# A change to a kernel

A Trainium2 kernel in raw Bass. Each change is traced through the code before it is run; then its result is given, and at the end why.

## The inputs

From the reference program:

~~~python
kernel_name = 'mk_prb_d1_jaxref_r8_60b734'
~~~

The reference program's inputs, by name, type and shape:

~~~text
L0_attn_hidden_states: float32 [1, 1024, 512]
L0_attn_q_a_w: float32 [512, 192]
L0_attn_q_a_norm_w: float32 [192]
L0_attn_q_b_w: float32 [192, 6144]
L0_attn_kv_a_w: float32 [512, 128]
L0_attn_kv_a_norm_w: float32 [64]
L0_attn_kv_b_w: float32 [64, 8192]
L0_attn_o_w: float32 [4096, 512]
L0_attn_idx_wq_w: float32 [512, 2048]
L0_attn_idx_wk_w: float32 [512, 128]
L0_attn_idx_weights_w: float32 [512, 16]
L0_ffn_router_w: float32 [8, 512]
L0_ffn_router_b: float32 [8]
L0_ffn_A: float32 [8, 16, 512]
L0_ffn_Bm: float32 [8, 512, 16]
~~~

## The kernel

This version passes the check below. Parts that the changes do not touch are left out, as marked.

~~~python
from contextlib import ExitStack
import numpy as np
import concourse.bass as bass
from concourse import mybir
F32 = mybir.dt.float32
F16 = mybir.dt.float16
ALU = mybir.AluOpType
ACT = mybir.ActivationFunctionType
AX = mybir.AxisListType
P = 128
S, HID = 1024, 512
NT = S // P
KT = HID // P
H, NOPE, ROPE, VD = 32, 128, 64, 128
NP = H // 2
QR, KVR = 192, 64
IH, ID, TOPK = 16, 128, 128
E, R = 8, 16
EPS = 1e-5
SCALING = 8.0 / R
C_Q, C_KV, C_IW, C_R, C_H = 0, QR, QR + KVR + ROPE, QR + KVR + ROPE + IH, QR + KVR + ROPE + IH + E
CW = C_H + E * R
# ... lines 23 to 25 left out
X_S, W_S, IQ_S, QL_S, WQ_S, Q_S, K_S = 64.0, 128.0, 32.0, 32.0, 64.0, 16.0, 16.0
PR_S, O_S, WVO_S, HW_S, B_S = 1024.0, 16.0, 256.0, 32.0, 128.0
OUT_S = O_S * WVO_S
assert HW_S * B_S == OUT_S
ORDER = [7, 0, 6, 1, 5, 2, 4, 3]
GROUPS = [[7, 6], [5, 4], [3, 2, 1]]
CH = 512
ARENA = 15040
def block_kernel(nc, x, wcat, wik, wiq, qbT, wkT, wvT, qpe, ow, bm, qnorm, kvnorm, rbias,
                 cosq, sinq, cosk, sink, ident_d, causal_d, out):
    with ExitStack() as ctx:
        def sb(name, shape, dt=F32):
            return ctx.enter_context(nc.sbuf_tensor(name, shape, dt))
        def sem(name):
            return ctx.enter_context(nc.semaphore(name))
        big = sb("big", [P, 2, NP, S], F16)
        iq = big[:, :, 0:IH, :]
        w1hi = sb("w1hi", [P, NP, 256], F16)
        w1lo = sb("w1lo", [P, NP, 256], F16)
        w2s = sb("w2s", [P, NP, 256], F16)
# ... lines 46 to 49 left out
        keyT = sb("keyT", [P, 2, 2, S], F16)
        val = sb("val", [P, 2, NT, KVR], F16)
        qlT = sb("qlT", [P, 4, S], F16)
        hwT = sb("hwT", [P, 2, S], F16)
        bmp = sb("bmp", [P, 2, HID], F16)
        ikT = sb("ikT", [P, 2, S], F16)
        ident = sb("ident", [P, P])
# ... lines 57 to 59 left out
        arena = sb("arena", [P, ARENA])
        def view(at, n, dt=F32):
            words = n if dt == F32 else n // 2
            assert at + words <= ARENA
            v = arena[:, at:at + words]
            return v if dt == F32 else v.bitcast(dt)
        half0 = big[:, 0, :, :].rearrange("p a b -> p (a b)")
        half1 = big[:, 1, :, :].rearrange("p a b -> p (a b)")
        x_sb = half0[:, 0:2 * NT * HID].bitcast(F32).rearrange("p (t d) -> p t d", t=NT)
        xn = half0[:, 8192:8192 + 4 * HID].bitcast(F32).rearrange("p (u d) -> p u d", u=2)
        wc = half1[:, 0:2 * KT * CW].bitcast(F32).rearrange("p (k n) -> p k n", k=KT)
        wcp = half1[:, 2 * KT * CW:4 * KT * CW].rearrange("p (s k n) -> p s k n", s=2, k=KT)
        wk32 = half1[:, 4 * KT * CW:4 * KT * CW + 2 * KT * ID].bitcast(F32).rearrange("p (k n) -> p k n", k=KT)
        bm32 = half1[:, 4 * KT * CW + 2 * KT * ID:4 * KT * CW + 2 * KT * ID + 2 * HID].bitcast(F32)
# ... lines 74 to 78 left out
        kc = view(o + 2048, NT * 192).rearrange("p (t n) -> p t n", t=NT)
        tmp = view(o + 2048 + 1536, NT * QR).rearrange("p (t n) -> p t n", t=NT)
        o += 2048 + 1536 + 1536
        sqd = kc[:, 0, :]
        wq32 = view(o, 2 * HID).rearrange("p (u k n) -> p u k n", u=2, k=KT)
        wqp = view(o + 1024, 4 * HID, F16).rearrange("p (u s k n) -> p u s k n", u=2, s=2, k=KT)
        wikp = keyT[:, 0, 0, :].rearrange("p (s k n) -> p s k n", s=2, k=KT)
        relu_b = view(o, 2 * S).rearrange("p (u n) -> p u n", u=2)
# ... lines 87 to 93 stand in the diff
        raw = view(4096, S)
        swp = view(4096 + S, S)
        rt = view(6144, S)
        pr = view(7168, 4 * S).rearrange("p (u k) -> p u k", u=4)
        pT = view(11264, 4 * S, F16).rearrange("p (u s k) -> p u s k", u=2, s=2)
        op = view(13312, NT * P).rearrange("p (k r) -> p k r", k=NT)
        xr = view(0, 2 * HID).rearrange("p (u n) -> p u n", u=2)
# ... lines 101 to 108 left out
        st = small[:, 0:NT * 6].rearrange("p (t n) -> p t n", t=NT)
        mv = small[:, 48:64].rearrange("p (t n) -> p t n", t=NT)
        ve = small[:, 64:72]
        sd = small[:, 72:80]
        rstd = small[:, 80:88]
# ... lines 114 to 125 left out
        rinv = small[:, 380:388]
        eps_t = small[:, 400:401]
        gwork = sb("gwork", [P, NT, 16])
        grep = sb("grep", [P, NT, 8])
# ... lines 130 to 143 stand in the diff
        pj_mm = sem("pj_mm"); pj_done = sem("pj_done")
        bar = sem("bar")
        wik_lo = sem("wik_lo")
        ik_mm = sem("ik_mm"); ik_hi = sem("ik_hi"); ik_lo = sem("ik_lo")
        ld_wq = [sem("ld_wq0"), sem("ld_wq1")]
        wq_sc = sem("wq_sc"); wq_hi = sem("wq_hi"); wq_lo = sem("wq_lo")
        iq_mm = sem("iq_mm"); iq_hi = sem("iq_hi"); iq_lo = sem("iq_lo")
        idx_init = sem("idx_init"); idx_mm = sem("idx_mm"); relu_done = sem("relu_done"); acc_done = sem("acc_done")
        tk_max = sem("tk_max"); tk_rep = sem("tk_rep"); mask_done = sem("mask_done")
        nrm = sem("nrm"); sq_done = sem("sq_done"); n_sqrt = sem("n_sqrt"); g_exp = sem("g_exp"); g_sub = sem("g_sub")
        tr_mm = sem("tr_mm"); tr_hi = sem("tr_hi"); tr_lo = sem("tr_lo"); v_hi = sem("v_hi")
        kc_done = sem("kc_done"); qn_done = sem("qn_done"); hw_done = sem("hw_done")
        ld_qw = [sem("ld_qw0"), sem("ld_qw1")]
        qw_mm = sem("qw_mm"); qw_hi = sem("qw_hi"); qw_lo = sem("qw_lo")
        s_mm = sem("s_mm"); max_done = sem("max_done"); exp_done = sem("exp_done")
        t_mm = sem("t_mm"); p_hi = sem("p_hi"); p_lo = sem("p_lo"); av_mm = sem("av_mm")
        ri_done = sem("ri_done"); o_done = sem("o_done")
        ot_mm = sem("ot_mm"); ot_hi = sem("ot_hi"); ot_lo = sem("ot_lo")
        qp_mm = sem("qp_mm"); qa_mm = sem("qa_mm"); raw_done = sem("raw_done"); qa_hi = sem("qa_hi"); qa_lo = sem("qa_lo")
        sw_done = sem("sw_done"); rot = sem("rot"); q_rot = sem("q_rot"); rope_h = sem("rope_h")
        ld_ow = [sem("ld_ow0"), sem("ld_ow1")]; vo_st = [sem("vo_st0"), sem("vo_st1")]; ld_vo = sem("ld_vo")
        rsn_done = sem("rsn_done"); pool_n = sem("pool_n"); eps_ok = sem("eps_ok"); gw_done = sem("gw_done")
        vo_mm = sem("vo_mm"); vo_hi = sem("vo_hi"); vo_lo = sem("vo_lo")
# ... lines 167 to 169 left out
        def wait_alone(eng, semaphore, value):
            if eng not in stood:
                stood[eng] = sem(f"stood{len(stood)}")
            eng.wait_ge(semaphore, value).then_inc(stood[eng], 1)
        block = ctx.enter_context(nc.Block())
        ds = bass.ds
        def barrier(eng, n):
            eng.drain().then_inc(bar, 1)
            eng.wait_ge(bar, 5 * n)
# ... lines 179 to 189 left out
        for s_ in range(16):
            RING += [("T", s_, c) for c in range(NCH[s_ % 8])]
            RING += [("Q", Q_AT[s_])] if s_ in Q_AT else []
            RING += [("O", O_AT[s_])] if s_ in O_AT else []
        RING_AT = {use: n for n, use in enumerate(RING)}
        USES = len(RING)
# ... lines 196 to 210 stand in the diff
            sp.dma_start(rbs, rbias).then_inc(ld_c, 16)
            sp.dma_start(ck, cosk.rearrange("(t p) j -> p t j", p=P)).then_inc(ld_c, 16)
            sp.dma_start(sk, sink.rearrange("(t p) j -> p t j", p=P)).then_inc(ld_c, 16)
            sp.dma_start(bm32, bm).then_inc(ld_c, 16)
            sp.dma_start(cq[:], cosq).then_inc(ld_cq, 16)
            sp.dma_start(sq[:], sinq).then_inc(ld_cq, 16)
            barrier(sp, 1)
# ... lines 218 to 237 left out
                             qpe[:, :, ds(2 * p, 2), :]).then_inc(ld_qw[u], 16)
            load_qw(0, 0, True)
            load_qw(1, 1, True)
# ... lines 241 to 246 stand in the diff
                if not first:
                    wait_alone(sp, vo_mm, p - 1)
                sp.dma_start(ow_s[:, u], ow_v[:, ds(2 * p, 2), :]).then_inc(ld_ow[u], 16)
                sp.dma_start(wv_s[:, u], wvT[:, ds(2 * p, 2), :]).then_inc(ld_ow[u], 16)
            def store_vo(p, u):
# ... lines 252 to 259 stand in the diff
                load_ow(2 * i + 1, 1, False)
                store_vo(2 * i - 1, 1)
# ... lines 262 to 274 stand in the diff
                wait_alone(sp, vo_st[u], 16 * NP // 2)
            wait_alone(sp, qa_mm, 2 * NP)
            for j, w_ in enumerate((w1hi, w1lo, w2s)):
                sp.dma_start(w_[:].rearrange("p (a b) n -> p a (b n)", b=4),
                             wvo_d[4 * j:4 * j + 4].rearrange("a p n -> p a n")).then_inc(ld_vo, 16)
            wait_alone(sp, rot, 3 * NP)
# ... lines 281 to 283 left out
            barrier(sp, 3)
# ... lines 285 to 299 left out
            store(NT - 1, 1)
            for u in range(2):
                wait_alone(sp, stored[u], 16 * NT // 2)
# ... lines 303 to 309 stand in the diff
                    pe.wait_ge(xlo_done, t - 1)
                for k in range(KT):
                    last = nc.tensor.transpose(psT[u][:, k * P:(k + 1) * P], xn[:, u, k * P:(k + 1) * P], ident[:])
                last.then_inc(xT_done, 1)
            def rows_proj(t, u, first):
                pe.wait_ge(xlo_done, t + 1)
                if not first:
                    pe.wait_ge(pj_done, t - 1)
                ins = 0
                for k in range(KT):
                    for a, b in ((0, 0), (0, 1), (1, 0)):
                        last = mm(psS[u][:, 0:CW], xnT[:, a, k, ds(t * P, P)], wcp[:, b, k, :],
# ... lines 322 to 337 stand in the diff
                for k in range(KT):
                    for a, b in ((0, 0), (0, 1), (1, 0)):
                        last = mm(dst, w[:, a, k, :], xnT[:, b, k, c * CH:(c + 1) * CH],
                                  start=ins == 0, stop=ins == 3 * KT - 1)
                        ins += 1
                last.then_inc(semaphore, 1)
# ... lines 344 to 350 left out
            def idx_head(t, n, bank, job, back):
                kw = P * (t + 1)
                if back:
                    pe.wait_ge(relu_done, job - back + 1)
                for a, b in ((0, 0), (0, 1), (1, 0)):
                    for c in range(0, kw, CH):
                        w = min(CH, kw - c)
                        last = mm(bank[:, c:c + w], iq[:, a, n, t * P:(t + 1) * P], ikT[:, b, c:c + w],
# ... lines 359 to 383 left out
            def qw_pair(p, u, first):
# ... lines 385 to 387 left out
                for h in range(2):
                    for k in range(2):
                        last = mm(psT[u][:, 128 * k + 64 * (1 - h):128 * k + 64 * (2 - h)],
                                  qb_s[:, u, h, 128 * k:128 * (k + 1)], wk_s[:, u, h, :], start=True, stop=True)
                last.then_inc(qw_mm, 1)
            def third_idx(n, u, first):
                for g_, t in enumerate(GROUPS[2]):
                    bank = (psS[0][:, 0:CH], psS[1][:, 0:CH], psS[0][:, CH:S])[g_]
# ... lines 396 to 403 left out
            for src, ready in ((qn[:, :, 0:P], qn_done), (qn[:, :, P:2 * P], qn_done),
# ... lines 405 to 407 left out
                for c in range(2):
                    if job >= 2:
                        pe.wait_ge(tr_lo, job - 1)
                    else:
                        pe.wait_ge(qw_lo, 4 * NP)
                    for j in range(4):
# ... lines 414 to 419 stand in the diff
                if not first:
                    pe.wait_ge(vo_lo, p - 1)
                for h in range(2):
                    last = mm(psT[u][64 * h:64 * (h + 1), :], wv_s[:, u, h, :], ow_s[:, u, h, :], start=True, stop=True)
                last.then_inc(vo_mm, 1)
            for u in range(2):
                vo_pair(u, u, True)
# ... lines 427 to 432 stand in the diff
                while m >= 0 and ((RING[m][0] == "O" and first) or (RING[m][0] == "Q" and last_pair)):
                    m -= 3
                if m < 0 and first:
# ... lines 436 to 438 left out
                what, at, *c = RING[m]
                if what == "T":
                    pe.wait_ge(p_lo, chunks_before(2 * p + at // 8, at % 8) + c[0] + 1)
                elif what == "O":
                    pe.wait_ge(ot_lo, 2 * p + at - 1)
                elif at < 2:
# ... lines 445 to 473 stand in the diff
                    pe.wait_ge(o_done, head)
                dst = psO[:, k * KVR:(k + 1) * KVR]
                for j in range(NB[k]):
                    for n, (a, b) in enumerate(((0, 0), (0, 1), (1, 0))):
                        last = mm(dst, pT[:, k % 2, a, j * P:(j + 1) * P], val[:, b, j, :],
                                  start=j == 0 and n == 0, stop=j == NB[k] - 1 and n == 2)
                last.then_inc(av_mm, 1)
            def out_T(bank, p, c):
                pe.wait_ge(o_done, 2 * p + 2)
                for j in range(4):
                    last = nc.tensor.transpose(bank[:, j * P:(j + 1) * P], op[:, ORDER.index(4 * c + j), :], ident[:])
                last.then_inc(ot_mm, 1)
            def pair(p, v, first, last_pair):
                for n, (what, at, *c) in enumerate(RING):
                    if what == "T":
                        h, k = at // 8, at % 8
                        if c[0] == 0:
                            if at:
                                step_end(p, v, at - 1, first, last_pair)
                            pe.wait_ge(exp_done, 16 * p + at + 1)
                        wait_bank(p, n, first, last_pair)
                        for j in range(4 * c[0], min(4 * c[0] + 4, NB[k])):
                            last = nc.tensor.transpose(psT[n % 3][:, (j % 4) * P:(j % 4 + 1) * P],
                                                       pr[:, k % 4, j * P:(j + 1) * P], ident[:])
# ... lines 498 to 504 stand in the diff
                step_end(p, v, 15, first, last_pair)
            def step_end(p, v, s, first, last_pair):
                if s + AHEAD < 16:
                    scores(p, v, s + AHEAD, False)
                elif not last_pair:
                    scores(p + 1, 1 - v, s + AHEAD - 16, False)
                if s:
# ... lines 512 to 523 stand in the diff
                pair(2 * i + 1, 1, False, False)
                pair(2 * i + 2, 0, False, False)
            pair(NP - 1, 1, False, True)
            values(H - 1, 7)
            for c in range(2):
                pe.wait_ge(p_lo, H * CPH)
                out_T(psT[c], NP - 1, c)
            barrier(pe, 3)
            pe.wait_ge(ld_vo, 80)
            def final(t, u, first):
# ... lines 534 to 539 left out
                for a, b in ((0, 0), (0, 1), (1, 0)):
                    last = mm(psS[u][:, 0:CH], hwT[:, a, rows_], bmp[:, b, :], start=False, stop=(a, b) == (1, 0))
                last.then_inc(fin_mm, 1)
            final(0, 0, True)
            final(1, 1, True)
            with pe.Fori(1, NT // 2) as i:
                final(2 * i, 0, False)
                final(2 * i + 1, 1, False)
        @block.scalar
# ... lines 549 to 574 stand in the diff
                act.wait_ge(ik_mm, c + 1)
                copy(ikT[:, 0, c * CH:(c + 1) * CH], psT[c][:], sc).then_inc(ik_hi, 1)
            rsc = IH ** -0.5 * ID ** -0.5 / (IQ_S * IQ_S)
            def iq_hi_(n, q, u, c):
                act.wait_ge(iq_mm, q + 1)
                copy(iq[:, 0, n, c * CH:(c + 1) * CH], psT[u][:], sc).then_inc(iq_hi, 1)
            def relu_head(dst, bank, t, job, back):
                kw = P * (t + 1)
                act.wait_ge(idx_mm, job + 1)
                if back:
                    act.wait_ge(acc_done, job - back + 1)
                nc.scalar.activation(dst[:, 0:kw], bank[:, 0:kw], ACT.Relu, scale=rsc).then_inc(relu_done, 1)
# ... lines 587 to 605 left out
            nc.scalar.activation(sdn[:, 0], ssq[:, 0], ACT.Sqrt, bias=eps_t, scale=1.0 / QR).then_inc(n_sqrt, 1)
            nc.scalar.activation(sdn[:, 1], ssq[:, 1], ACT.Sqrt, bias=eps_t, scale=1.0 / KVR).then_inc(n_sqrt, 1)
# ... lines 608 to 615 left out
            def third_relu(n, u, first):
                for g_, t in enumerate(GROUPS[2]):
                    bank = (psS[0][:, 0:CH], psS[1][:, 0:CH], psS[0][:, CH:S])[g_]
                    dst = (relu_b[:, 0, 0:CH], relu_b[:, 1, 0:CH], relu_b[:, 0, CH:S])[g_]
                    relu_head(dst, bank, t, 3 * n + (4 * IH + g_), 0 if first and u == 0 else 3)
                act.wait_ge(qw_mm, n + 1)
                copy(w1hi[:, n, 128:256], psT[u][:, 0:128], WQ_S).then_inc(qw_hi, 1)
                copy(w2s[:, n, 128:256], psT[u][:, 128:256], WQ_S).then_inc(qw_hi, 1)
                copy(w1hi[:, n, 0:128], pe_s[:, u, 0, :], WQ_S).then_inc(qw_hi, 1)
# ... lines 625 to 631 stand in the diff
                for u in range(2):
                    third_relu(2 * i + u, u, False)
            copy(val[:, 0], kc[:, :, KVR:2 * KVR], K_S).then_inc(v_hi, 1)
            for job, (dst, s) in enumerate(((qlT[:, 0], QL_S), (qlT[:, 2], QL_S), (keyT[:, 0, 0], K_S),
                                            (keyT[:, 0, 1], K_S), (hwT[:, 0], HW_S * SCALING))):
# ... lines 637 to 653 stand in the diff
                if j < 2:
# ... lines 655 to 665 stand in the diff
                act.wait_ge(max_done, 16 * p + s + 1)
                nc.scalar.activation(pr[:, k % 4, 0:kw], pr[:, k % 4, 0:kw], ACT.Exp, bias=nmax[:, k % 4:k % 4 + 1],
                                     scale=-1.0, accum_out=rsum[:, h, k:k + 1]).then_inc(exp_done, 1)
            def p_hi_chunk(bank, p, s, c, fresh):
# ... lines 670 to 674 left out
                copy(pT[:, k % 2, 0, c * CH:c * CH + w], bank[:, 0:w], PR_S).then_inc(p_hi, 1)
            def ot_evac(bank, p, c):
                act.wait_ge(ot_mm, 2 * p + c + 1)
                copy(big[:, 0, p, c * CH:(c + 1) * CH], bank[:], O_S / (PR_S * K_S)).then_inc(ot_hi, 1)
            def pair(p, v, first, last_pair):
                for n, (what, at, *c) in enumerate(RING):
                    if what == "T":
                        p_hi_chunk(psT[n % 3], p, at, c[0], first and at < 2)
                        if c[0] == NCH[at % 8] - 1:
                            if at + AHEAD - 1 < 16:
                                exp_step(p, at + AHEAD - 1)
# ... lines 686 to 696 stand in the diff
            with act.Fori(0, NP // 2 - 1) as i:
                pair(2 * i + 1, 1, False, False)
                pair(2 * i + 2, 0, False, False)
            pair(NP - 1, 1, False, True)
            for c in range(2):
                ot_evac(psT[c], NP - 1, c)
            barrier(act, 3)
        @block.vector
        def _(dve):
            v = nc.vector
            count = {}
            def link(ins, s=nrm):
                count[s] = count.get(s, 0) + 1
                ins.then_inc(s, 1)
# ... lines 711 to 734 stand in the diff
                v.tensor_scalar(xn[:, u, :], x_sb[:, t, :], mv[:, t, 0:1], rstd[:, ds(t, 1)],
                                ALU.subtract, ALU.mult).then_inc(xn_done, 1)
            def rows_lo(t, u):
# ... lines 738 to 751 stand in the diff
                dve.wait_ge(ik_hi, c + 1)
                low(ikT[:, 1, c * CH:(c + 1) * CH], psT[c][:], sc, ikT[:, 0, c * CH:(c + 1) * CH]).then_inc(ik_lo, 1)
            dve.wait_ge(idx_init, 2)
            def iq_lo_(n, q, u, c):
                dve.wait_ge(iq_hi, q + 1)
                cs = slice(c * CH, (c + 1) * CH)
                low(iq[:, 1, n, cs], psT[u][:], sc, iq[:, 0, n, cs]).then_inc(iq_lo, 1)
            def acc(src, t, n, job, back):
                row = bias[:, TOFF[t]:TOFF[t + 1]]
                dve.wait_ge(relu_done, job + 1)
                if back:
                    dve.wait_ge(acc_done, job - back + 1)
                v.scalar_tensor_tensor(out=row, in0=src[:, 0:P * (t + 1)], scalar=proj[:, t, ds(C_IW + n, 1)],
                                       in1=row, op0=ALU.mult, op1=ALU.add).then_inc(acc_done, 1)
# ... lines 766 to 783 left out
            def top_max(group, r, g_, rows_, done, first):
                if not first:
                    wait_alone(dve, tk_rep, len(group) * r + (done + g_ + 1 - len(group)))
                v.max(m8[:, g_], rows_[g_]).then_inc(tk_max, 1)
            def top_mark(group, r, g_, rows_, done):
                wait_alone(dve, tk_max, len(group) * r + (done + g_ + 1))
                v.match_replace(out=rows_[g_], in_to_replace=m8[:, g_], in_values=rows_[g_], imm_value=TAKEN).then_inc(tk_rep, 1)
            def mask(rows_, done):
                dve.wait_ge(tk_rep, done)
                for row in rows_:
                    v.tensor_scalar(row, row, HALF_TAKEN, NEG, ALU.is_gt, ALU.mult).then_inc(mask_done, 1)
            def rows_of(group):
                return [bias[:, TOFF[t]:TOFF[t + 1]] for t in group]
            g0, g1, g2 = GROUPS
# ... lines 798 to 831 left out
            def third(n, u, first):
# ... lines 833 to 841 left out
                low(w1lo[:, n, 128:256], psT[u][:, 0:128], WQ_S, w1hi[:, n, 128:256]).then_inc(qw_lo, 1)
                low(w2s[64:128, n, 128:256], psT[u][64:128, 128:256], WQ_S, w2s[64:128, n, 128:256]).then_inc(qw_lo, 1)
                low(w1lo[:, n, 0:128], pe_s[:, u, 0, :], WQ_S, w1hi[:, n, 0:128]).then_inc(qw_lo, 1)
                low(w2s[64:128, n, 0:128], pe_s[64:128, u, 1, :], WQ_S, w2s[64:128, n, 0:128]).then_inc(qw_lo, 1)
# ... lines 846 to 850 left out
            done3 = done + 2 * (TOPK // 8)
            mask(rows_of(g1), done3)
            dve.wait_ge(v_hi, 1)
            low(val[:, 1], kc[:, :, KVR:2 * KVR], K_S, val[:, 0])
            for job, (dh, dl, s, rows_) in enumerate((
                    (qlT[:, 0], qlT[:, 1], QL_S, P), (qlT[:, 2], qlT[:, 3], QL_S, 64), (keyT[:, 0, 0], keyT[:, 1, 0], K_S, P),
                    (keyT[:, 0, 1], keyT[:, 1, 1], K_S, P), (hwT[:, 0], hwT[:, 1], HW_S * SCALING, P))):
# ... lines 858 to 879 stand in the diff
                dve.wait_ge(qa_hi, 4 * p + 2 * j - 2)
                low(Q[64:128, v_, 1, 0, cs], bank[64:128, :], qs, Q[64:128, v_, 0, 0, cs]).then_inc(qa_lo, 1)
                low(Q[0:64, v_, 1, 1, cs], bank[0:64, :], qs, Q[0:64, v_, 0, 1, cs]).then_inc(qa_lo, 1)
            def rope_hi(p, v_):
# ... lines 884 to 889 stand in the diff
                if not fresh:
                    head = 2 * p + s // 8
                    prev = chunks_before(head, k - 3) if k >= 3 else chunks_before(head - 1, k + 5)
                    wait_alone(dve, t_mm, prev)
                    wait_alone(dve, exp_done, 16 * p + s - 3)
                wait_alone(dve, s_mm, 16 * p + s + 1)
                v.tensor_tensor_reduce(out=pr[:, k % 4, 0:kw], in0=psS[k % 2][:, 0:kw], in1=bias[:, TOFF[t]:TOFF[t + 1]],
                                       scale=-c_s, scalar=3e38, op0=ALU.add, op1=ALU.min,
                                       accum_out=nmax[:, k % 4:k % 4 + 1]).then_inc(max_done, 1)
            def p_low_chunk(bank, p, s, c):
# ... lines 900 to 902 left out
                low(pT[:, k % 2, 1, c * CH:c * CH + w], bank[:, 0:w], PR_S,
                    pT[:, k % 2, 0, c * CH:c * CH + w]).then_inc(p_lo, 1)
            def head_out(p, h):
                head = 2 * p + h
                dve.wait_ge(exp_done, 8 * head + 8)
                v.reciprocal(rinv, rsum[:, h, :]).then_inc(ri_done, 1)
# ... lines 909 to 914 left out
            def ot_low(bank, p, c):
                dve.wait_ge(ot_hi, 2 * p + c + 1)
                low(big[:, 1, p, c * CH:(c + 1) * CH], bank[:], O_S / (PR_S * K_S),
                    big[:, 0, p, c * CH:(c + 1) * CH]).then_inc(ot_lo, 1)
            def pair(p, v_, first, last_pair):
                for n, (what, at, *c) in enumerate(RING):
                    if what == "T":
                        p_low_chunk(psT[n % 3], p, at, c[0])
                        if c[0] == NCH[at % 8] - 1:
                            if at + AHEAD < 16:
                                row_max(p, at + AHEAD, first and at + AHEAD < 4)
                            elif not last_pair:
                                row_max(p + 1, at + AHEAD - 16, False)
                        if at % 8 == 0 and c[0] == NCH[0] - 1 and not (first and at == 0):
                            head_out(p if at else p - 1, 0 if at else 1)
                        if at == ROPE_AT and c[0] == NCH[at % 8] - 1 and not last_pair:
                            rope_hi(p + 1, 1 - v_)
                    elif what == "Q" and at >= 2 and not last_pair:
# ... lines 933 to 941 stand in the diff
            with dve.Fori(0, NP // 2 - 1) as i:
                pair(2 * i + 1, 1, False, False)
                pair(2 * i + 2, 0, False, False)
            pair(NP - 1, 1, False, True)
            head_out(NP - 1, 1)
            for c in range(2):
                ot_low(psT[c], NP - 1, c)
            barrier(dve, 3)
            def final(t, u, first):
# ... lines 951 to 954 left out
                v.scalar_tensor_tensor(out=res[:, u], in0=psS[u][:, 0:CH], scalar=1.0 / OUT_S, in1=xr[:, u],
                                       op0=ALU.mult, op1=ALU.add).then_inc(fin_done, 1)
# ... lines 957 to 962 left out
        def _(pool):
# ... lines 964 to 1009 left out
            for at in (0, 2 * KVR):
# ... lines 1011 to 1013 left out
                if at:
                    ins.then_inc(kc_done, 1)
                else:
                    link(ins)
            pool.wait_ge(kc_done, 1)
            pool.wait_ge(gw_done, 1)
            for t in range(NT):
                ins = mul(tmp[:, t, 0:P].rearrange("p (e r) -> p e r", e=E),
# ... lines 1022 to 1028 stand in the diff
                g.tensor_tensor(swp, swp, sq[:], ALU.mult).then_inc(rot, 1)
                g.tensor_tensor(raw, raw, cq[:], ALU.mult).then_inc(rot, 1)
                pool.wait_ge(rot, 3 * p + 2)
                if not (isinstance(p, int) and p == 0):
                    pool.wait_ge(q_rot, 2 * p)
                g.tensor_tensor(rt, raw, swp, ALU.add).then_inc(rot, 1)
                pool.wait_ge(rope_h, 2 * p + 2)
# ... lines 1036 to 1041 stand in the diff
                rope(2 * i + 1, 1)
            barrier(pool, 3)
def kernel(**inputs):
    import concourse.bacc as _bacc
# ... lines 1046 to 1088 left out
~~~

## The check

Each version is built for the chip and then run in the instruction-level simulator with its race detector on. The run must end, and the outputs must be finite and agree with the reference within bounds. A version can fail by a data race, a semaphore race, a deadlock, NaN or inf, wrong values, a read of memory that it has not written, or a refusal by the build. The simulator fills memory that was never written with NaN and refuses most reads of bytes that still belong to an earlier tile.

## Change 1, to the kernel above

~~~diff
--- before.py
+++ after.py
@@ -87,7 +87,7 @@
         qb_s = view(0, 2 * 512).rearrange("p (u h r) -> p u h r", u=2, h=2)
         wk_s = view(1024, 2 * 128).rearrange("p (u h r) -> p u h r", u=2, h=2)
         pe_s = view(1280, 2 * 256).rearrange("p (u k n) -> p u k n", u=2, k=2)
-        ow_s = view(0, 2 * 2 * HID).rearrange("p (u h n) -> p u h n", u=2, h=2)
+        ow_s = view(ARENA - 4 * HID, 2 * 2 * HID).rearrange("p (u h n) -> p u h n", u=2, h=2)
         wv_s = view(2048, 2 * P).rearrange("p (u h r) -> p u h r", u=2, h=2)
         vo_s = view(2304, 4 * HID, F16).rearrange("p (u s n) -> p u s n", u=2, s=2)
         Q = view(0, 8 * S, F16).rearrange("p (v s h q) -> p v s h q", v=2, s=2, h=2)
@@ -130,14 +130,15 @@
         gout = sb("gout", [P, NT, 16])
         qnw = sb("qnw", [P, QR])
         kvw = sb("kvw", [P, KVR])
-        ckv = w2s[:].rearrange("p a b -> p (a b)")
+        ckv = hwT[:].rearrange("p a b -> p (a b)")
         ck = ckv[:, 0:512].bitcast(F32).rearrange("p (t j) -> p t j", t=NT)
         sk = ckv[:, 512:1024].bitcast(F32).rearrange("p (t j) -> p t j", t=NT)
         psS = [ctx.enter_context(nc.psum_tensor(f"psS{u}", [P, S], F32)) for u in range(2)]
         psT = [ctx.enter_context(nc.psum_tensor(f"psT{u}", [P, CH], F32)) for u in range(3)]
         psO = ctx.enter_context(nc.psum_tensor("psO", [P, CH], F32))
+        q0_bank = [psS[j // 2][:, (j % 2) * CH:(j % 2 + 1) * CH] for j in range(4)]
         ld_x = [sem("ld_x0"), sem("ld_x1")]
-        ld_wc = sem("ld_wc"); ld_c = sem("ld_c"); ld_cq = sem("ld_cq")
+        ld_wc = sem("ld_wc"); ld_id = sem("ld_id"); ld_c = sem("ld_c"); ld_cq = sem("ld_cq")
         wc_hi = sem("wc_hi"); wc_lo = sem("wc_lo")
         st_done = sem("st_done"); ve_done = sem("ve_done"); sd_done = sem("sd_done"); rs_done = sem("rs_done")
         xn_done = sem("xn_done"); xT_done = sem("xT_done"); xhi_done = sem("xhi_done"); xlo_done = sem("xlo_done")
@@ -196,15 +197,15 @@
         assert USES % 3 == 0
         def bank_of(*use):
             return psT[RING_AT[use] % 3]
-        n_const = 9
+        n_const = 8
         @block.sync
         def _(sp):
             xv = x.rearrange("(t p) d -> p t d", p=P)
-            sp.dma_start(x_sb[:, 0:4, :], xv[:, 0:4, :]).then_inc(ld_x[0], 16)
-            sp.dma_start(x_sb[:, 4:8, :], xv[:, 4:8, :]).then_inc(ld_x[1], 16)
+            sp.dma_start(x_sb[:, 0:2, :], xv[:, 0:2, :]).then_inc(ld_x[0], 16)
+            sp.dma_start(ident[:], ident_d).then_inc(ld_id, 16)
             sp.dma_start(wc, wcat.rearrange("(k p) n -> p k n", p=P)).then_inc(ld_wc, 16)
+            sp.dma_start(x_sb[:, 2:8, :], xv[:, 2:8, :]).then_inc(ld_x[1], 16)
             sp.dma_start(wk32, wik.rearrange("(k p) n -> p k n", p=P)).then_inc(ld_c, 16)
-            sp.dma_start(ident[:], ident_d).then_inc(ld_c, 16)
             sp.dma_start(causal[:], causal_d).then_inc(ld_c, 16)
             sp.dma_start(qnw[:], qnorm).then_inc(ld_c, 16)
             sp.dma_start(kvw[:], kvnorm).then_inc(ld_c, 16)
@@ -241,6 +242,12 @@
             with sp.Fori(1, NP // 2) as i:
                 load_qw(2 * i, 0, False)
                 load_qw(2 * i + 1, 1, False)
+            def swap(p):
+                wait_alone(sp, raw_done, 2 * p + 2)
+                if not (isinstance(p, int) and p == 0):
+                    wait_alone(sp, rot, 3 * p)
+                sp.dma_start(swp[0:P:2, :], raw[1:P:2, :]).then_inc(sw_done, 16)
+                sp.dma_start(swp[1:P:2, :], raw[0:P:2, :]).then_inc(sw_done, 16)
             wait_alone(sp, qw_lo, 4 * NP)
             ow_v = ow.rearrange("(h d) n -> d h n", d=P)
             def load_ow(p, u, first):
@@ -252,8 +259,10 @@
                 wait_alone(sp, vo_lo, p + 1)
                 sp.dma_start(wvo_d[ds(p, 1)].rearrange("a p n -> (a p) n"),
                              vo_s[:, u].rearrange("p s n -> p (s n)")).then_inc(vo_st[u], 16)
+            wait_alone(sp, acc_done, 7 * IH)
             load_ow(0, 0, True)
             load_ow(1, 1, True)
+            swap(0)
             with sp.Fori(1, NP // 2) as i:
                 load_ow(2 * i, 0, False)
                 store_vo(2 * i - 2, 0)
@@ -262,13 +271,6 @@
             store_vo(NP - 2, 0)
             store_vo(NP - 1, 1)
             barrier(sp, 2)
-            def swap(p):
-                wait_alone(sp, raw_done, 2 * p + 2)
-                if not (isinstance(p, int) and p == 0):
-                    wait_alone(sp, rot, 3 * p)
-                sp.dma_start(swp[0:P:2, :], raw[1:P:2, :]).then_inc(sw_done, 16)
-                sp.dma_start(swp[1:P:2, :], raw[0:P:2, :]).then_inc(sw_done, 16)
-            swap(0)
             with sp.Fori(1, NP) as p:
                 swap(p)
             for u in range(2):
@@ -303,7 +305,7 @@
         @block.tensor
         def _(pe):
             mm = nc.tensor.matmul
-            pe.wait_ge(ld_c, 16 * n_const)
+            pe.wait_ge(ld_id, 16)
             def rows_T(t, u, first):
                 pe.wait_ge(xn_done, t + 1)
                 if not first:
@@ -322,16 +324,20 @@
                                   start=ins == 0, stop=ins == 3 * KT - 1)
                         ins += 1
                 last.then_inc(pj_mm, 1)
-            def rows_pair(i, first):
-                rows_T(2 * i, 0, first)
-                rows_T(2 * i + 1, 1, first)
+            def rows_pair(i, first, last):
+                for u in range(2):
+                    if not last:
+                        rows_T(2 * i + 2 + u, u, False)
                 if first:
                     pe.wait_ge(wc_lo, 1)
-                rows_proj(2 * i, 0, first)
-                rows_proj(2 * i + 1, 1, first)
-            rows_pair(0, True)
-            with pe.Fori(1, NT // 2) as i:
-                rows_pair(i, False)
+                for u in range(2):
+                    rows_proj(2 * i + u, u, first)
+            rows_T(0, 0, True)
+            rows_T(1, 1, True)
+            rows_pair(0, True, False)
+            with pe.Fori(1, NT // 2 - 1) as i:
+                rows_pair(i, False, False)
+            rows_pair(NT // 2 - 1, False, True)
             barrier(pe, 1)
             def indexer(dst, w, c, semaphore):
                 ins = 0
@@ -414,6 +420,31 @@
                         last = nc.tensor.transpose(psT[job % 2][:, j * P:(j + 1) * P], src[:, 4 * c + j, :], ident[:])
                     last.then_inc(tr_mm, 1)
                     job += 1
+            def q_job(bank, p, j):
+                cs = slice((j % 2) * CH, (j % 2 + 1) * CH)
+                ws = slice(128 * (j // 2), 128 * (j // 2 + 1))
+                mm(bank, w1hi[:, p, ws], qlT[:, 0, cs], start=True, stop=False)
+                mm(bank, w1hi[:, p, ws], qlT[:, 1, cs], start=False, stop=False)
+                mm(bank, w1lo[:, p, ws], qlT[:, 0, cs], start=False, stop=False)
+                mm(bank, w2s[:, p, ws], qlT[:, 2, cs], start=False, stop=False)
+                mm(bank, w2s[0:64, p, ws], qlT[0:64, 3, cs], start=False, stop=True).then_inc(qp_mm if j < 2 else qa_mm, 1)
+            def scores(p, v, s, fresh):
+                h, k = s // 8, s % 8
+                t = ORDER[k]
+                kw = P * (t + 1)
+                if s == 0:
+                    pe.wait_ge(q_rot, 2 * p + 2)
+                    pe.wait_ge(qa_lo, 4 * p + 4)
+                if not fresh:
+                    pe.wait_ge(max_done, 16 * p + s - 1)
+                for a, b in ((0, 0), (0, 1), (1, 0)):
+                    for c in range(0, kw, CH):
+                        w = min(CH, kw - c)
+                        last = mm(psS[k % 2][:, c:c + w], Q[:, v, a, h, t * P:(t + 1) * P], keyT[:, b, h, c:c + w],
+                                  start=(a, b) == (0, 0), stop=(a, b) == (1, 0))
+                last.then_inc(s_mm, 1)
+            for j in range(4):
+                q_job(q0_bank[j], 0, j)
             pe.wait_ge(tr_lo, 10)
             def vo_pair(p, u, first):
                 pe.wait_ge(ld_ow[u], 32 if first else 16 * (p - u) + 32)
@@ -427,6 +458,8 @@
             with pe.Fori(1, NP // 2) as i:
                 for u in range(2):
                     vo_pair(2 * i + u, u, False)
+            scores(0, 0, 0, True)
+            scores(0, 0, 1, True)
             barrier(pe, 2)
             def wait_bank(p, n, first, last_pair):
                 m = n - 3
@@ -445,29 +478,6 @@
                     pe.wait_ge(raw_done, 2 * p + at + 3)
                 else:
                     pe.wait_ge(qa_lo, 4 * p + 2 * at + 2)
-            def q_job(bank, p, j):
-                cs = slice((j % 2) * CH, (j % 2 + 1) * CH)
-                ws = slice(128 * (j // 2), 128 * (j // 2 + 1))
-                mm(bank[:], w1hi[:, p, ws], qlT[:, 0, cs], start=True, stop=False)
-                mm(bank[:], w1hi[:, p, ws], qlT[:, 1, cs], start=False, stop=False)
-                mm(bank[:], w1lo[:, p, ws], qlT[:, 0, cs], start=False, stop=False)
-                mm(bank[:], w2s[:, p, ws], qlT[:, 2, cs], start=False, stop=False)
-                mm(bank[:], w2s[0:64, p, ws], qlT[0:64, 3, cs], start=False, stop=True).then_inc(qp_mm if j < 2 else qa_mm, 1)
-            def scores(p, v, s, fresh):
-                h, k = s // 8, s % 8
-                t = ORDER[k]
-                kw = P * (t + 1)
-                if s == 0:
-                    pe.wait_ge(q_rot, 2 * p + 2)
-                    pe.wait_ge(qa_lo, 4 * p + 4)
-                if not fresh:
-                    pe.wait_ge(max_done, 16 * p + s - 1)
-                for a, b in ((0, 0), (0, 1), (1, 0)):
-                    for c in range(0, kw, CH):
-                        w = min(CH, kw - c)
-                        last = mm(psS[k % 2][:, c:c + w], Q[:, v, a, h, t * P:(t + 1) * P], keyT[:, b, h, c:c + w],
-                                  start=(a, b) == (0, 0), stop=(a, b) == (1, 0))
-                last.then_inc(s_mm, 1)
             def values(head, k):
                 pe.wait_ge(p_lo, chunks_before(head, k + 1))
                 if k == 0 and not (isinstance(head, int) and head == 0):
@@ -498,7 +508,7 @@
                         last.then_inc(t_mm, 1)
                     elif what == "Q" and not last_pair:
                         wait_bank(p, n, first, last_pair)
-                        q_job(psT[n % 3], p + 1, at)
+                        q_job(psT[n % 3][:], p + 1, at)
                     elif what == "O" and not first:
                         wait_bank(p, n, first, last_pair)
                         out_T(psT[n % 3], p - 1, at)
@@ -512,12 +522,6 @@
                     values(2 * p + (s - 1) // 8, (s - 1) % 8)
                 elif not first:
                     values(2 * p - 1, 7)
-            for j in range(4):
-                if j == 3:
-                    pe.wait_ge(raw_done, 1)
-                q_job(psT[j % 3], 0, j)
-            scores(0, 0, 0, True)
-            scores(0, 0, 1, True)
             scores(0, 0, 2, False)
             pair(0, 0, True, False)
             with pe.Fori(0, NP // 2 - 1) as i:
@@ -549,26 +553,30 @@
         def _(act):
             def copy(dst, src, scale):
                 return nc.scalar.activation(dst, src, ACT.Copy, scale=scale)
-            act.wait_ge(ld_wc, 16)
-            copy(wcp[:, 0], wc, W_S).then_inc(wc_hi, 1)
-            act.wait_ge(ld_c, 16 * n_const)
-            copy(wikp[:, 0], wk32, W_S).then_inc(wc_hi, 1)
-            copy(bmp[:, 0, :], bm32, B_S).then_inc(wc_hi, 1)
             act.wait_ge(ve_done, 1)
-            nc.scalar.activation(sd, ve, ACT.Sqrt).then_inc(sd_done, 1)
+            nc.scalar.activation(sd[:, 0:2], ve[:, 0:2], ACT.Sqrt).then_inc(sd_done, 1)
             def rows_hi(t, u):
                 act.wait_ge(xT_done, t + 1)
                 copy(xnT[:, 0, :, ds(t * P, P)], psT[u][:].rearrange("p (k q) -> p k q", k=KT), X_S).then_inc(xhi_done, 1)
             def rows_pj(t, u):
                 act.wait_ge(pj_mm, t + 1)
                 copy(proj[:, t, :], psS[u][:, 0:CW], 1.0 / (X_S * W_S)).then_inc(pj_done, 1)
-            def rows_pair(i):
-                rows_hi(2 * i, 0)
-                rows_hi(2 * i + 1, 1)
+            rows_hi(0, 0)
+            rows_hi(1, 1)
+            act.wait_ge(ld_wc, 16)
+            copy(wcp[:, 0], wc, W_S).then_inc(wc_hi, 1)
+            act.wait_ge(ve_done, 2)
+            nc.scalar.activation(sd[:, 2:NT], ve[:, 2:NT], ACT.Sqrt).then_inc(sd_done, 1)
+            with act.Fori(0, NT // 2 - 1) as i:
+                rows_hi(2 * i + 2, 0)
+                rows_hi(2 * i + 3, 1)
                 rows_pj(2 * i, 0)
                 rows_pj(2 * i + 1, 1)
-            with act.Fori(0, NT // 2) as i:
-                rows_pair(i)
+            act.wait_ge(ld_c, 16 * n_const)
+            copy(wikp[:, 0], wk32, W_S).then_inc(wc_hi, 1)
+            copy(bmp[:, 0, :], bm32, B_S).then_inc(wc_hi, 1)
+            rows_pj(NT - 2, 0)
+            rows_pj(NT - 1, 1)
             barrier(act, 1)
             sc = IQ_S / (X_S * W_S)
             for c in range(2):
@@ -625,7 +633,6 @@
                 copy(w2s[:, n, 0:128], pe_s[:, u, 1, :], WQ_S).then_inc(qw_hi, 1)
             act.wait_ge(wq_lo, 2 * IH)
             act.wait_ge(iq_mm, 2 * IH)
-            act.wait_ge(kc_done, 1)
             for u in range(2):
                 third_relu(u, u, True)
             with act.Fori(1, IH // 2) as i:
@@ -637,17 +644,6 @@
                 for c in range(2):
                     act.wait_ge(tr_mm, 2 * job + c + 1)
                     copy(dst[:, c * CH:(c + 1) * CH], psT[c][:], s).then_inc(tr_hi, 1)
-            def vo_hi_(p, u, first):
-                act.wait_ge(vo_mm, p + 1)
-                if not first:
-                    act.wait_ge(vo_st[u], 8 * (p - u))
-                copy(vo_s[:, u, 0, :], psT[u][:], WVO_S).then_inc(vo_hi, 1)
-            for u in range(2):
-                vo_hi_(u, u, True)
-            with act.Fori(1, NP // 2) as i:
-                for u in range(2):
-                    vo_hi_(2 * i + u, u, False)
-            barrier(act, 2)
             qs = 1.0 / (QL_S * WQ_S)
             def q_evac(bank, p, v, j):
                 cs = slice((j % 2) * CH, (j % 2 + 1) * CH)
@@ -655,11 +651,24 @@
                     act.wait_ge(qp_mm, 2 * p + j + 1)
                     if j == 0 and not (isinstance(p, int) and p == 0):
                         act.wait_ge(rot, 3 * p)
-                    copy(raw[:, cs], bank[:], qs * Q_S).then_inc(raw_done, 1)
+                    copy(raw[:, cs], bank, qs * Q_S).then_inc(raw_done, 1)
                 else:
                     act.wait_ge(qa_mm, 2 * p + j - 1)
                     copy(Q[64:128, v, 0, 0, cs], bank[64:128, :], qs * Q_S).then_inc(qa_hi, 1)
                     copy(Q[0:64, v, 0, 1, cs], bank[0:64, :], qs * Q_S).then_inc(qa_hi, 1)
+            for j in range(4):
+                q_evac(q0_bank[j], 0, 0, j)
+            def vo_hi_(p, u, first):
+                act.wait_ge(vo_mm, p + 1)
+                if not first:
+                    act.wait_ge(vo_st[u], 8 * (p - u))
+                copy(vo_s[:, u, 0, :], psT[u][:], WVO_S).then_inc(vo_hi, 1)
+            for u in range(2):
+                vo_hi_(u, u, True)
+            with act.Fori(1, NP // 2) as i:
+                for u in range(2):
+                    vo_hi_(2 * i + u, u, False)
+            barrier(act, 2)
             def exp_step(p, s):
                 h, k = s // 8, s % 8
                 kw = P * NB[k]
@@ -686,11 +695,9 @@
                             elif not last_pair:
                                 exp_step(p + 1, at + AHEAD - 17)
                     elif what == "Q" and not last_pair:
-                        q_evac(psT[n % 3], p + 1, 1 - v, at)
+                        q_evac(psT[n % 3][:], p + 1, 1 - v, at)
                     elif what == "O" and not first:
                         ot_evac(psT[n % 3], p - 1, at)
-            for j in range(4):
-                q_evac(psT[j % 3], 0, 0, j)
             exp_step(0, 0)
             exp_step(0, 1)
             pair(0, 0, True, False)
@@ -711,24 +718,19 @@
                 dve.wait_ge(s, count[s])
             def low(dst, src, scale, hi):
                 return v.scalar_tensor_tensor(out=dst, in0=src, scalar=scale, in1=hi, op0=ALU.mult, op1=ALU.subtract)
-            for c in range(2):
+            def stats(c, a, b):
                 dve.wait_ge(ld_x[c], 16)
-                with dve.Fori(4 * c, 4 * c + 4) as t:
+                for t in range(a, b):
                     v.bn_stats(st[:, t, :], x_sb[:, t, :]).then_inc(st_done, 1)
-            dve.wait_ge(st_done, NT)
-            for t in range(NT):
-                v.bn_aggr(mv[:, t, :], st[:, t, :]).then_inc(st_done, 1)
-            dve.wait_ge(st_done, 2 * NT)
-            v.tensor_scalar(ve, mv[:, :, 1], EPS, None, ALU.add).then_inc(ve_done, 1)
-            dve.wait_ge(wc_hi, 3)
-            low(wcp[:, 1].rearrange("p k n -> p (k n)"), wc.rearrange("p k n -> p (k n)"), W_S,
-                wcp[:, 0].rearrange("p k n -> p (k n)")).then_inc(wc_lo, 1)
-            low(wikp[:, 1].rearrange("p k n -> p (k n)"), wk32.rearrange("p k n -> p (k n)"), W_S,
-                wikp[:, 0].rearrange("p k n -> p (k n)")).then_inc(wc_lo, 1)
-            low(bmp[:, 1, :], bm32, B_S, bmp[:, 0, :]).then_inc(wc_lo, 1)
-            dve.wait_ge(sd_done, 1)
-            v.reciprocal(rstd, sd).then_inc(rs_done, 1)
-            dve.wait_ge(rs_done, 1)
+                dve.wait_ge(st_done, a + b)
+                for t in range(a, b):
+                    v.bn_aggr(mv[:, t, :], st[:, t, :]).then_inc(st_done, 1)
+                dve.wait_ge(st_done, 2 * b)
+                v.tensor_scalar(ve[:, a:b], mv[:, a:b, 1], EPS, None, ALU.add).then_inc(ve_done, 1)
+            def deviations(c, a, b):
+                dve.wait_ge(sd_done, c + 1)
+                v.reciprocal(rstd[:, a:b], sd[:, a:b]).then_inc(rs_done, 1)
+                dve.wait_ge(rs_done, c + 1)
             def rows_n(t, u, first):
                 if not first:
                     dve.wait_ge(xT_done, t - 1)
@@ -738,14 +740,26 @@
                 dve.wait_ge(xhi_done, t + 1)
                 low(xnT[:, 1, :, ds(t * P, P)], psT[u][:].rearrange("p (k q) -> p k q", k=KT), X_S,
                     xnT[:, 0, :, ds(t * P, P)]).then_inc(xlo_done, 1)
-            def rows_pair(i, first):
-                rows_n(2 * i, 0, first)
-                rows_n(2 * i + 1, 1, first)
+            stats(0, 0, 2)
+            deviations(0, 0, 2)
+            rows_n(0, 0, True)
+            rows_n(1, 1, True)
+            rows_lo(0, 0)
+            rows_lo(1, 1)
+            dve.wait_ge(wc_hi, 1)
+            low(wcp[:, 1].rearrange("p k n -> p (k n)"), wc.rearrange("p k n -> p (k n)"), W_S,
+                wcp[:, 0].rearrange("p k n -> p (k n)")).then_inc(wc_lo, 1)
+            stats(1, 2, NT)
+            deviations(1, 2, NT)
+            with dve.Fori(1, NT // 2) as i:
+                rows_n(2 * i, 0, False)
+                rows_n(2 * i + 1, 1, False)
                 rows_lo(2 * i, 0)
                 rows_lo(2 * i + 1, 1)
-            rows_pair(0, True)
-            with dve.Fori(1, NT // 2) as i:
-                rows_pair(i, False)
+            dve.wait_ge(wc_hi, 3)
+            low(wikp[:, 1].rearrange("p k n -> p (k n)"), wk32.rearrange("p k n -> p (k n)"), W_S,
+                wikp[:, 0].rearrange("p k n -> p (k n)")).then_inc(wc_lo, 1)
+            low(bmp[:, 1, :], bm32, B_S, bmp[:, 0, :]).then_inc(wc_lo, 1)
             barrier(dve, 1)
             sc = IQ_S / (X_S * W_S)
             for c in range(2):
@@ -858,22 +872,6 @@
                 for c in range(2):
                     dve.wait_ge(tr_hi, 2 * job + c + 1)
                     low(dl[0:rows_, c * CH:(c + 1) * CH], psT[c][0:rows_, :], s, dh[0:rows_, c * CH:(c + 1) * CH]).then_inc(tr_lo, 1)
-            dve.wait_ge(acc_done, 7 * IH)
-            def fourth(n, u, first):
-                for g_ in range(3):
-                    top_max(g2, n, g_, rows_of(g2), done3, first and u == 0)
-                for g_ in range(3):
-                    top_mark(g2, n, g_, rows_of(g2), done3)
-                dve.wait_ge(vo_hi, n + 1)
-                low(vo_s[:, u, 1, :], psT[u][:], WVO_S, vo_s[:, u, 0, :]).then_inc(vo_lo, 1)
-            for u in range(2):
-                fourth(u, u, True)
-            with dve.Fori(1, IH // 2) as i:
-                for u in range(2):
-                    fourth(2 * i + u, u, False)
-            mask(rows_of(g2), done3 + 3 * (TOPK // 8))
-            barrier(dve, 2)
-            c_s = (NOPE + ROPE) ** -0.5 / (Q_S * K_S)
             qs = Q_S / (QL_S * WQ_S)
             def q_low(bank, p, v_, j):
                 cs = slice((j % 2) * CH, (j % 2 + 1) * CH)
@@ -884,6 +882,27 @@
                 dve.wait_ge(rot, 3 * p + 3)
                 v.tensor_copy(Q[0:64, v_, 0, 0, :], rt[0:64, :]).then_inc(rope_h, 1)
                 v.tensor_copy(Q[64:128, v_, 0, 1, :], rt[64:128, :]).then_inc(rope_h, 1)
+            for j in (2, 3):
+                q_low(q0_bank[j], 0, 0, j)
+            dve.wait_ge(acc_done, 7 * IH)
+            def fourth(n, u, first):
+                for g_ in range(3):
+                    top_max(g2, n, g_, rows_of(g2), done3, first and u == 0)
+                for g_ in range(3):
+                    top_mark(g2, n, g_, rows_of(g2), done3)
+                dve.wait_ge(vo_hi, n + 1)
+                low(vo_s[:, u, 1, :], psT[u][:], WVO_S, vo_s[:, u, 0, :]).then_inc(vo_lo, 1)
+            for u in range(2):
+                fourth(u, u, True)
+            fourth(2, 0, False)
+            fourth(3, 1, False)
+            rope_hi(0, 0)
+            with dve.Fori(2, IH // 2) as i:
+                for u in range(2):
+                    fourth(2 * i + u, u, False)
+            mask(rows_of(g2), done3 + 3 * (TOPK // 8))
+            barrier(dve, 2)
+            c_s = (NOPE + ROPE) ** -0.5 / (Q_S * K_S)
             def row_max(p, s, fresh):
                 k = s % 8
                 t, kw = ORDER[k], P * NB[k]
@@ -933,9 +952,6 @@
                         q_low(psT[n % 3], p + 1, 1 - v_, at)
                     elif what == "O" and not first:
                         ot_low(psT[n % 3], p - 1, at)
-            for j in (2, 3):
-                q_low(psT[j % 3], 0, 0, j)
-            rope_hi(0, 0)
             for s in range(3):
                 row_max(0, s, True)
             pair(0, 0, True, False)
@@ -1022,7 +1038,6 @@
                           proj[:, t, C_H:C_H + P].rearrange("p (e r) -> p e r", e=E),
                           gw[:, t, :].unsqueeze(2).broadcast_to([P, E, R]))
                 ins.then_inc(hw_done, 1)
-            barrier(pool, 2)
             pool.wait_ge(ld_cq, 32)
             def rope(p, v_):
                 pool.wait_ge(sw_done, 32 * p + 32)
@@ -1036,6 +1051,7 @@
                 g.tensor_tensor(Q[0:64, v_, 1, 0, :], rt[0:64, :], Q[0:64, v_, 0, 0, :], ALU.subtract).then_inc(q_rot, 1)
                 g.tensor_tensor(Q[64:128, v_, 1, 1, :], rt[64:128, :], Q[64:128, v_, 0, 1, :], ALU.subtract).then_inc(q_rot, 1)
             rope(0, 0)
+            barrier(pool, 2)
             rope(1, 1)
             with pool.Fori(1, NP // 2) as i:
                 rope(2 * i, 0)
~~~

### Trace

1. Hunks in order.
- `ow_s` moves to `view(ARENA - 4 * HID, ...)`. `ckv` moves from `w2s` to `hwT`. `q0_bank` (four halves of `psS`) and `ld_id` are new.
- `n_const` goes 9 → 8. x loads as tiles 0-1 and 2-7, and `ident` gets its own semaphore.
- SP: `swap` is defined earlier, `wait_alone(sp, acc_done, 7 * IH)` is added, and `swap(0)` precedes barrier 2.
- PE: waits `ld_id`, and row transposes run one pair ahead. `q_job(q0_bank[j], 0, j)` and `scores(0,0,0)`, `scores(0,0,1)` move before barrier 2.
- ACT: the sqrt is split, weight copies are reordered, `act.wait_ge(kc_done, 1)` is removed, and the first `q_evac` moves ahead.
- DVE: statistics are split, weight lows reordered, and `q_low` and `rope_hi(0, 0)` moved ahead.
- Pool: `rope(0, 0)` moves before barrier 2.

2. Constants and loads. `ld_c` now has wk32, causal, qnw, kvw, rbs, ck, sk, bm32: 8 DMAs, which matches `n_const`. `ident` is read in PE transposes, and PE waits `ld_id` 16, the full count of its one DMA.

3. Statistics counts. `stats(0,0,2)`: two `bn_stats` give st_done 2 = a+b, and two aggregates give 4 = 2b. `stats(1,2,8)`: 4+6 = 10 = a+b, then 16 = 2b. `ve_done`, `sd_done` and `rs_done` reach 1, then 2, with matching waits. `rows_n(0)` needs rstd[0:2] only.

4. Could the row pipeline deadlock?
- First trip: DVE issues `rows_n` 0 and 1, PE transposes 0 and 1, ACT copies the highs, DVE does the lows. ACT copies `wcp` (wc_hi 1), DVE lowers it (wc_lo 1) and runs `stats(1,...)`, which gives ve_done 2 for ACT.
- PE pair 0: T(2) waits xn_done 3 and xlo_done 1; T(3) waits 4 and 2; then wc_lo 1 and proj 0, 1. ACT runs hi 2, 3, then pj 0, 1.
- Middle, i=1: T(4) waits xlo_done 3, so tile 2 has left psT[0]. proj(2) waits pj_done 1, and proj(0) was copied.
- Last: PE loop i=1,2 transposes 4..7 and projects 2..5; the final pair projects 6, 7. ACT's loop does hi 2..7 and pj 0..5, then pj 6, 7. DVE covers 2..7. No cycle.
- The `wikp` and `bmp` lows wait wc_hi 3, and barrier 1 precedes the indexer's use.

5. Arena words. wq32 (1024) plus wqp (1024) fill to ARENA exactly if o = 15040-2048 = 12992. The line that first sets o is left out, but 4096 for xnT, 8*472 = 3776 for proj and 5120 give 12992. Then `ow_s` aliases `relu_b` at 12992..15040. Its last readers are `acc`: 7 tiles * 16 heads = 112 = `7 * IH`, exactly the added SP wait. pT (11264..13312) and op (13312..14336) also overlap `ow_s`, but are first used after barrier 2.

6. Early Q. Q with v=0 is words 0..2048. wv_s is 2048..2304 and vo_s 2304..3328, inside v=1, unused until after barrier 2. Q v=0 overlaps qb_s, wk_s and pe_s. PE waits `qw_lo, 4 * NP` (the last use of each) before the transposes, and `q_evac` follows qa_mm. Closed.

7. raw/swp/rt (4096..7168) would cover proj. Can proj still be read? `acc` reads `proj[:, t, ds(C_IW + n, 1)]`; SP's swap waits acc_done 112. ACT's raw write follows PE, which follows the final `qw_lo` of DVE's FIFO; the body of `third` is partly left out. Pool's hw products read proj and feed tmp, transposed before `q_job`; the `hw_done` wait value is left out, but job 9 transposes tiles 4..7 and so needs them all.

8. Operands of `q_job` stand before `pe.wait_ge(tr_lo, 10)`. Does it read unfinished `qlT`? Those lows are jobs 0..3, and job 9 waited tr_lo 8. Highs precede lows through tr_hi. keyT is needed only by `scores`, after tr_lo 10.

9. psS banks. The third indexer's reads by ACT precede its qw_hi copies, and DVE's `acc` waits relu_done before qw_lo. `scores(0,0,0)` overwrites psS[0] after q_rot 2, which needs sw_done 32, which needs raw_done 2: both raw reads are over. `scores(0,0,1)` overwrites psS[1] after qa_lo 4. DVE waits qa_hi 2 for j=2 and 4 for j=3, so it does not read a bank beside ACT. Each `q_job` has a bank of its own.

10. Barrier 2 cycle? PE needs q_rot 2 and qa_lo 4. Pool gives q_rot before its barrier, needing sw_done 32 (SP before its barrier) and rope_h 2 (DVE after `fourth(3)`). `fourth(2)` needs vo_hi 3: vo_mm 3, vo_st[0] 16, ld_ow[0] 64, the last two reached in SP's loop after `swap(0)`, which needs only raw_done 2. ACT gives that before `vo_hi_`. No cycle. Then `scores(0,0,2)` waits max_done 1 from `row_max(0,0)`. Good.

11. `ckv` in `hwT[:, 0]`: 1024 f16 elements, same span as before. The readers are not printed, but ck/sk belong to the key rotation ending in kc_done. ACT writes hwT in tr jobs 8 and 9, after the key transposes, whose source is kc. Earlier w2s writes no longer conflict, so that purpose of the removed wait is met.

12. The removed wait also stood before `copy(val[:, 0], kc[:, :, KVR:2 * KVR], K_S)`. Who writes columns 64..128? The printed Pool loop `for at in (0, 2*KVR)`, which raises kc_done, handles columns 0 and 128 onward. The middle columns have another writer, whose lines and onward signals are left out, as are ACT lines 608-615. No printed line orders ACT against it, and none shows it unordered. This stays open.

13. Legality. `q0_bank` entries are APs; `mm(bank, ...)`, `copy(raw[:, cs], bank, ...)` and `bank[64:128, :]` are plain slices, each 512 fp32 in one bank. GpSimd's moved `rope` touches SBUF only. `c_s` is defined before `row_max` is called.

14. Weighing. Counts, banks and aliases that can be followed all close. The riskiest new accesses are the early `ow_s` load, closed by `wait_alone(sp, acc_done, 7 * IH)`, and the early scores into psS, closed by the q_rot and qa_lo waits. The residual risk is the `val` copy of step 12; if its writer proved unordered, a data race would come first. The forecast is a pass with that reservation.

Verdict before the run: it passes the check (chance of passing: 60 in 100).

### Result

The version failed with a data race.

~~~text
RaceCondition: Single-core race (core 0)
READ(arena) without proper synchronization with prior op WRITE(arena) which is Pool instruction #116, but this READ is only synchronized with Pool instructions through #111.
Prior Instruction I-7010 :  PL TensorTensor wait:S[pool_n]>=3 out=[dt.float32@arena_set+9984:[[15040, 128], [192, 8], [1, 64]]] in=[dt.float32@arena_set+11456:[[15040, 128], [192, 8], [1, 64]], dt.float32@kvw_set:[[64, 128], [0, 8], [1, 64]]] op=AluOpType.mult  update:S[pool_n]++1
Current Instruction I-4434 : ACT Activation out=[dt.float16@val_set:[[1024, 128], [1, 512]]] in=[dt.float32@arena_set+9984:[[15040, 128], [192, 8], [1, 64]], 0, 16, 0] func=ActivationFunctionType.Copy  update:S[v_hi]++1
~~~

## Trying a fix

Step 12 found this. Pool #116 writes `arena_set+9984`, 64 past `kc` at 9920: columns 64..128. ACT's `val` copy (I-4434) reads them, covered only through #111. The removed `act.wait_ge(kc_done, 1)` supplied the order; it belongs directly before this copy.

~~~diff
--- before.py
+++ after.py
@@ -639,4 +639,5 @@
                 for u in range(2):
                     third_relu(2 * i + u, u, False)
+            act.wait_ge(kc_done, 1)
             copy(val[:, 0], kc[:, :, KVR:2 * KVR], K_S).then_inc(v_hi, 1)
             for job, (dst, s) in enumerate(((qlT[:, 0], QL_S), (qlT[:, 2], QL_S), (keyT[:, 0, 0], K_S),
~~~

`kc_done` follows the middle-column write, likely through left-out `link` waits, since the passing version relied on the same count. DVE's `low` into `val[:, 1]` inherits the order through `v_hi`, and ACT's later `hwT` writes also follow. Pool reaches `kc_done` without needing `v_hi`, as far as printed, so no cycle appears. The `third_relu` loop still starts without the wait. The main risk is a hidden race in the moved early Q work. Chance of passing: 83 in 100.

The patched version failed with a data race.

~~~text
RaceCondition: Single-core race (core 0)
WRITE(arena) without proper synchronization with prior op READ(arena) that updates vo_st0 to 128, but this WRITE only waited on vo_st0 >= 112. The prior op is SDMA packets on HWDGE queue of SP (qSPDynamicHW) engines 0,1,2,3,4,5,6,7,8,9,10,11,12,13,14,15 (#142 on engine 0).
Prior Instruction I-239 :  SP DMACopy out=[dt.float16@wvo_parts_set+1835008:[[1024, 128], [1, 1024]]] in=[dt.float16@arena_set+4608:[[30080, 128], [1, 1024]]] queue=qSPDynamicHW mode=Copy oob_is_err=True cce_op=AluOpType.bypass single_packet=False ant_dge_precooked=True  update:S[vo_st0]+=16
Current Instruction I-4521 : ACT Activation out=[dt.float16@arena_set+5120:[[30080, 64], [1, 512]]] in=[dt.float32@psT1_set:[[512, 64], [1, 512]], 0, 0.0078125, 0] func=ActivationFunctionType.Copy  update:S[qa_hi]++1
~~~

### A second try, on top of the first

The first fault is gone; one that it hid shows. I-239 is `store_vo(NP - 2, 0)`, the eighth store on `vo_st[0]`: 8*16 = 128. It reads `vo_s` from half 4608. I-4521 is `q_evac` for pair 1, j=2: `Q[0:64, 1, 0, 1, 0:512]` starts at half 5120, and ACT's last wait is `8 * (p - u)` = 112. Barrier 2 follows the store's issue, not its completion. Formerly `swap(0)` was queued behind the stores, so its writes followed their reads on each ring, and `sw_done` carried that onward. The change moved `swap(0)` ahead. SP must see both `vo_st` reach 128 before barrier 2. Moving its existing waits there covers both slots and every ACT, DVE and Pool write to v=1, which one ACT wait would cover less directly.

~~~diff
--- before.py
+++ after.py
@@ -271,9 +271,9 @@
             store_vo(NP - 2, 0)
             store_vo(NP - 1, 1)
+            for u in range(2):
+                wait_alone(sp, vo_st[u], 16 * NP // 2)
             barrier(sp, 2)
             with sp.Fori(1, NP) as p:
                 swap(p)
-            for u in range(2):
-                wait_alone(sp, vo_st[u], 16 * NP // 2)
             wait_alone(sp, qa_mm, 2 * NP)
             for j, w_ in enumerate((w1hi, w1lo, w2s)):
~~~

Each slot has NP // 2 = 8 stores, so both semaphores reach exactly 128, with all stores issued before the waits. The stores need only `vo_lo`, which DVE gives before its barrier, so no cycle arises. The reload of `wvo_d` still follows these waits in SP's order, and `swap(0)` stays early. What remains is a further race in the early Q work that the first two faults hid; the printed aliases show none. Chance of passing: 82 in 100.

The patched version passed the check.

The check reports no race with both fixes in place; the patched version was not run on a chip. It cures both faults, but adds more order than needed: every engine now meets barrier 2 after the last stores have completed, so their overlap with `scores(0, 0, 2)` and the first `exp_step` calls is given up. The second try's "must" was too strict: it is enough that the stores' reads are known to be over before the first writes to their bytes in v=1. `swap(0)` stays early. The wait on `vo_st[1]` was not tested alone. The first try's forecast guessed at left-out `link` waits.

## Why change 1 failed

The rule that decides the first fault is that engines order nothing between themselves. The Trainium skill's architecture overview says that they run independently and that unsynchronised access to shared memory is a real hazard. In the starting kernel the deleted `kc_done` wait covered the `val` copy too, although it stood before the third indexer round. A chip would be harmed whenever Pool lagged.

For the second fault the rule is that a store's source is free only once its reads are known to be over, and issuing the store does not show that. The full count of its semaphore does. Within one ring, a later packet's write that has completed shows it as well, which is what protected these lines before through `sw_done`, Pool and the waits that follow Pool. With `swap(0)` ahead of the stores, its completion says nothing of their reads. A chip would be harmed if ACT overwrote `vo_s` while a store was still reading it, and wrong values would reach `wvo_d`.

The trace in hindsight. Step 12 reached the very copy and said its ordering "stays open", yet the verdict was a pass. Step 11 accounted for only one purpose of the removed wait, the `w2s` alias of `ck` and `sk`. Nothing printed between the deletion and `copy(val[:, 0], ...)` waits on Pool. That was reason to forecast a race, although the writer of those columns is not printed.

Step 6 closed `vo_s` as "unused until after barrier 2". For the last store of each slot, that barrier shows only that SP issued it. In the failing version SP waited for their completion after its swap loop, too late for the writes in `pair(0, ...)`. Step 10 used the new place of `swap(0)` to rule out a cycle, but did not ask what its old place behind the stores had ordered. Step 14 was therefore false where it said that the aliases that can be followed all close: the overlap of `vo_s` with v=1 is printed and did not close. The patched version no longer depends on that place.

To carry over. When a wait is removed because one alias has moved, list every later access that relied on it, on that engine or on one that waits for it, up to a wait that gives the same order again. When a DMA is moved ahead of others on its queue, check what still shows that the reads of those others are over before their source bytes are reused: their own full count, or the completion of a DMA that still stands behind them on the same rings.
